# A change to a kernel

A Trainium2 kernel in raw Bass for eight cores. Each change is traced through the code before it is run; then its result is given, and at the end why.

## The inputs

From the reference program:

~~~python
kernel_name = 'mk_seq_preln_d2_jaxref_r8_130f69'
~~~

The reference program's inputs, by name, type and shape, before any split over the cores:

~~~text
L0_attn_x: float32 [2, 1024, 256]
L0_attn_wq: float32 [256, 256]
L0_attn_wk: float32 [256, 256]
L0_attn_wv: float32 [256, 256]
L0_attn_wo: float32 [256, 256]
L0_ffn_w1: float32 [682, 256]
L0_ffn_w3: float32 [682, 256]
L0_ffn_w2: float32 [256, 682]
L1_attn_Wq: float32 [256, 2048]
L1_attn_Wk: float32 [256, 512]
L1_attn_Wv: float32 [256, 512]
L1_attn_Wo: float32 [2048, 256]
L1_attn_bo: float32 [256]
L1_ffn_U: float32 [8, 256, 64]
L1_ffn_V: float32 [8, 64, 256]
L1_ffn_W1: float32 [256, 256]
L1_ffn_b1: float32 [256]
L1_ffn_W2: float32 [256, 8]
L1_ffn_b2: float32 [8]
~~~

## The kernel

This version passes the check below. Parts that the changes do not touch are left out, as marked.

~~~python
import concourse.bass as bass
from concourse import mybir
from contextlib import ExitStack
FP32 = mybir.dt.float32
FP32R = mybir.dt.float32r
BF16 = mybir.dt.bfloat16
ALU = mybir.AluOpType
ACT = mybir.ActivationFunctionType
AXIS = mybir.AxisListType
P = 128
BATCH, SEQ, DM = 2, 1024, 256
CORES = 8
SHARE = CORES // BATCH
TT = SEQ // P
NB = SEQ // P
OWN = SEQ // SHARE
OT = OWN // P
OB = P // SHARE
KC = DM // P
H0, HD0 = 16, 16
H1, G1, HD1 = 32, 8, 64
REP = H1 // G1
HID = int(2 * DM * 4 / 3)
HC = -(-HID // P)
EXPERTS, RANK = 8, 64
ER = EXPERTS * RANK // P
AUX = 6
# ... lines 28 to 30 left out
    def __init__(self, engine, semaphore, base=0):
        self.engine, self.semaphore, self.n, self.base = engine, semaphore, 0, base
# ... lines 33 to 36 left out
def row_norm(nc, ctx, name, tensors, x, tiles, xh, xl):
    rows = dict(zip(("stats", "mean_var", "var_eps", "std", "rstd"), tensors), xh=xh, xl=xl)
    for n in ("measured", "std_ready", "rstd_ready", "rows_ready", "turned", "high_ready", "low_ready"):
        rows[n] = ctx.enter_context(nc.semaphore(f"{name}_{n}"))
    per = min(4, tiles)
    return dict(rows, x=x, tiles=tiles, per=per, groups=tiles // per,
                slices=[slice(at, at + per) for at in range(0, tiles, per)])
def measure_rows(nc, dve, rows, t):
    group = t // rows["per"]
    tiles, mean_var = rows["slices"][group], rows["mean_var"]
    last = nc.vector.bn_stats(rows["stats"][:, t, :], rows["x"][:, t, :])
# ... lines 48 to 53 left out
        last = nc.vector.bn_aggr(mean_var[:, n, :], rows["stats"][:, n, :])
# ... lines 55 to 58 left out
def root_rows(nc, act, rows, group):
    tiles = rows["slices"][group]
    act.wait_ge(rows["measured"], 3 * group + 3)
    nc.scalar.activation(rows["std"][:, tiles], rows["var_eps"][:, tiles], ACT.Sqrt).then_inc(rows["std_ready"], 1)
def invert_rows(nc, dve, rows, group):
    tiles = rows["slices"][group]
    dve.wait_ge(rows["std_ready"], group + 1)
    nc.vector.reciprocal(rows["rstd"][:, tiles], rows["std"][:, tiles]).then_inc(rows["rstd_ready"], 1)
def normalise_rows(nc, dve, rows, group, xn):
    dve.wait_ge(rows["rstd_ready"], group + 1)
    for n, t in enumerate(range(rows["tiles"])[rows["slices"][group]]):
        last = nc.vector.tensor_scalar(xn[:, n, :], rows["x"][:, t, :], rows["mean_var"][:, t, 0:1],
                                       rows["rstd"][:, t:t + 1], ALU.subtract, ALU.mult)
    last.then_inc(rows["rows_ready"], 1)
def turn_rows(nc, pe, rows, group, xn, ident, banks):
    pe.wait_ge(rows["rows_ready"], group + 1)
# ... lines 75 to 77 left out
    last.then_inc(rows["turned"], 1)
def group_columns(rows, group):
    return slice(rows["per"] * P * group, rows["per"] * P * (group + 1))
def high_rows(nc, act, rows, group, banks):
    act.wait_ge(rows["turned"], group + 1)
    for c in range(KC):
        last = nc.scalar.activation(rows["xh"][:, c, group_columns(rows, group)], banks[:, c, 0:rows["per"] * P], ACT.Copy)
    last.then_inc(rows["high_ready"], 1)
def low_rows(nc, dve, rows, group, banks):
    cols = group_columns(rows, group)
    dve.wait_ge(rows["high_ready"], group + 1)
    for c in range(KC):
        last = nc.vector.tensor_tensor(rows["xl"][:, c, cols], banks[:, c, 0:rows["per"] * P], rows["xh"][:, c, cols],
                                       ALU.subtract)
    last.then_inc(rows["low_ready"], 1)
def split_weight(nc, pool, loaded, high_done, split, nth, raw, high, low):
    pool.wait_ge(loaded, 16)
    nc.gpsimd.tensor_copy(high, raw).then_inc(high_done, 1)
    pool.wait_ge(high_done, nth)
    nc.gpsimd.tensor_tensor(low, raw, high, ALU.subtract).then_inc(split, 1)
def three_pass(nc, out, pairs, low_wait=None):
    terms = [(a, bh) for (ah, al), (bh, bl) in pairs for a in (ah, al)]
    first_low = len(terms)
    terms += [(ah, bl) for (ah, al), (bh, bl) in pairs]
    for n, (a, b) in enumerate(terms):
        if n == first_low and low_wait:
            low_wait()
        last = nc.tensor.matmul(out, a, b, start=(n == 0), stop=(n == len(terms) - 1))
    return last
def layer0_attention(nc, rows, next_rows, x_dram, ident, masks_dram, psum, weight_parts, wq0, wk0, wv0, wo0, wo_sb, ternary, scales):
# ... lines 108 to 110 left out
    with ExitStack() as ctx:
        sb = lambda n, s, d=FP32: ctx.enter_context(nc.sbuf_tensor(f"a0_{n}", s, d))
        sem = lambda n: ctx.enter_context(nc.semaphore(f"a0_{n}"))
# ... lines 114 to 116 left out
        QUAD = 4
# ... lines 118 to 130 left out
        raw = [sb(f"raw{n}", [P, HC * DM]) for n in range(2)]
# ... lines 132 to 141 left out
        (ones_ready, summed, sign_steps, signs_done, edges_set) = map(sem, (
# ... lines 143 to 150 left out
        xh, xl = rows["xh"], rows["xl"]
# ... lines 152 to 159 left out
        (split_done, product, high_ready, low_done, values_copied, w_high, wo_in, masks_in, made, masks_made, cleared,
         zero_set, queries_zeroed, keys_zeroed) = map(sem, ("split", "product", "high_ready", "low_done", "values_copied", "w_high", "wo_in", "masks_in", "made",
                               "masks_made", "cleared", "zero_set", "queries_zeroed", "keys_zeroed"))
        def fetch(sp):
            for n, arrived in enumerate(x_in):
                tiles = slice(PIECE * n, PIECE * n + PIECE)
                sp.dma_start(rows["x"][:, tiles, :], x_dram[:, tiles, :]).then_inc(arrived, 16)
# ... lines 167 to 184 left out
        def prepare(pool):
# ... lines 186 to 199 left out
            for n, to in enumerate((mask_q, mask_k)):
                nc.gpsimd.tensor_copy(to[:, :], out_sb[:, n * P:n * P + P]).then_inc(masks_made, 1)
# ... lines 202 to 222 left out
        PROJ_BANKS, EARLY = 5, 10
        NORM_BANKS = [psum[:, 6:8, :], psum[:, 3:5, :]]
# ... lines 225 to 227 left out
        turned, copied, projected, added = map(sem, ("turned", "copied", "projected", "added"))
        (max_rows, values_ready, small_filled, small_free, scores_ready, exps_done, pvs_done, outs_copied,
         neg_ready, high_done, recip_done) = map(sem, (
# ... lines 231 to 239 left out
        SEGS = []
# ... lines 241 to 258 left out
        MAX_STEPS, TURN_STEP = 30, 32
        OUT_STEPS = (7, 12)
        ABS_STEPS, SCALE_STEPS = (1, 6, 24), (8, 14, 32)
        FIRST = [(n, "max", n, 0) for n in range(len(SEGS))] + [(len(SEGS), "turn", 0, 0)]
# ... lines 263 to 269 left out
        for quad in range(QUADS):
            steps = [[] for _ in STEPS]
            if quad + 1 < QUADS:
                own = [sum(many * (q1 - q0 + P) for _, _, many, q0, q1 in STEPS[:t + 1]) for t in range(MAX_STEPS)]
# ... lines 274 to 297 left out
        with nc.Block() as block:
            @block.sync
            def _(sp):
# ... lines 301 to 311 left out
                def put_max(quad):
                    sp.wait_ge(small_free, number["turn", 0, quad] + 1)
                    for row, part in ((MAX_ROW, max_high), (MAX_ROW + 1, max_low)):
                        sp.dma_start(q3[quad % 2][row:row + 1, :, :].rearrange("o h n -> o (h n)").bitcast(FP32),
                                     part[:, :].bitcast(FP32)).then_inc(max_rows, 16)
                def store(c, half):
                    cols = slice(512 * half, 512 * half + 512)
                    for w in range(2):
                        sp.wait_ge(low_done, PROJECTIONS.index((w, c, half)) + 1)
                        for part, tile in enumerate(dst[w]):
                            sp.dma_start(scratch[w][part, c, :, cols], tile[:, c, cols]).then_inc(stored[c][half], 16)
# ... lines 323 to 335 left out
                def load_ternary(n):
                    sp.dma_start(raw[n % 2][:, :], ternary[n][0].rearrange("p a b -> p (a b)")).then_inc(raw_in[n % 2], 16)
# ... lines 338 to 351 left out
            def _(pool):
# ... lines 353 to 368 left out
            def _(dve):
# ... lines 370 to 373 left out
                def take_signs(bank, n):
# ... lines 375 to 382 left out
                    signs = ternary[n][1]
# ... lines 384 to 386 left out
                    nc.vector.scalar_tensor_tensor(signs, raw[n % 2][:, :], half_scale[:, n:n + 1], signs.bitcast(FP32), ALU.is_gt,
                                                   ALU.subtract).then_inc(signs_done, 1)
                def small(n, kind, arg, quad):
                    bank = psum[:, small_bank(n), :]
# ... lines 391 to 408 left out
                    elif kind == "turn":
                        if quad > 0:
                            dve.wait_ge(max_rows, quad * 32)
                        nc.vector.tensor_copy(max_high[:, :], bank[0:QUAD * NB, 0:P]).then_inc(high_done, 1)
                        dve.wait_ge(high_done, quad + 1)
                        nc.vector.tensor_tensor(max_low[:, :], bank[0:QUAD * NB, 0:P], max_high[:, :],
                                                ALU.subtract).then_inc(small_free, 1)
                    else:
                        view = bank.rearrange("p (b h d) -> p b h d", b=4, h=QUAD)
                        nc.vector.reciprocal(recip[:, :, :], view[:, :, :, HD0]).then_inc(recip_done, 1)
                        dve.wait_ge(recip_done, 2 * quad + arg + 1)
                        slot, at = quad // PER_SLOT, QUAD * HD0 * (quad % PER_SLOT)
                        to = qh_flat[:, slot * SEQ + 512 * arg:slot * SEQ + 512 * arg + 512]
                        to = to.rearrange("p (b c) -> p b c", b=4)[:, :, at:at + QUAD * HD0]
# ... lines 423 to 426 left out
                def project(n):
# ... lines 428 to 432 left out
                    dve.wait_ge(high_ready, n + 1)
                    nc.vector.tensor_tensor(low[at].bitcast(FP32R), psum[:, n % PROJ_BANKS, :], high[at],
                                            ALU.subtract).then_inc(low_done, 1)
# ... lines 436 to 472 left out
            def _(act):
# ... lines 474 to 491 left out
                for n, (w, c, t) in enumerate(PROJECTIONS):
# ... lines 493 to 498 left out
                    else:
                        part = dst[w][0][:, c, 512 * t:512 * t + 512]
                        nc.scalar.activation(part.bitcast(FP32R), psum[:, n % PROJ_BANKS, :], ACT.Copy)\
                            .then_inc(high_ready, 1)
# ... lines 503 to 517 left out
                for t in range(TT):
                    if t == 1:
                        take_out_half(1)
                    act.wait_ge(turned, t + 1)
# ... lines 522 to 529 left out
            def _(pe):
                def small(n, kind, arg, quad):
                    bank = psum[:, small_bank(n), :]
                    if n >= RING:
                        pe.wait_ge(small_free, n + 1 - RING)
                    if kind == "max":
                        qb, h0, many, s, width = SEGS[arg]
                        if n == 0:
                            pe.wait_ge(masks_made, 2)
                            pe.wait_ge(rows["low_ready"], 2)
# ... lines 540 to 543 left out
                        for h in range(h0, h0 + many):
                            to = bank[:, (h - h0) * width:(h - h0) * width + width]
# ... lines 546 to 565 left out
                def scores(quad, t):
# ... lines 567 to 571 left out
                    for h in range(h0, h0 + many):
                        to = score_bank(n, many, q1 - q0)[:, h - h0, :]
# ... lines 574 to 591 left out
                def project(n):
# ... lines 593 to 595 left out
                    pe.wait_ge(rows["low_ready"], 1 + (t if w < 2 else t // 4))
# ... lines 597 to 603 left out
                    if n == 3:
                        pe.wait_ge(rows["low_ready"], 2)
                    bank = psum[:, n % PROJ_BANKS, :]
# ... lines 607 to 609 left out
                    else:
                        bank, cols = bank[:, 0:DM], slice(t * P, (t + 1) * P)
                        pairs = [((xh[:, k, cols], xl[:, k, cols]), (wh[w][:, k, :], wl[w][:, k, :])) for k in range(KC)]
                    three_pass(nc, bank, pairs).then_inc(product, 1)
# ... lines 614 to 639 left out
                def turn(t):
# ... lines 641 to 643 left out
                    for c in range(KC):
                        last = nc.tensor.transpose(psum[:, t % 2, c * P:c * P + P], qh[:, c, t * P:t * P + P],
                                                   ident[:, :])
                    last.then_inc(turned, 1)
                pe.wait_ge(wo_in, 16)
                turn(0)
                for t in range(TT):
# ... lines 651 to 655 left out
                    for c in range(KC):
                        last = nc.tensor.matmul(psum[:, 2 + t % 2, 0:DM], turned_sb[:, t % 2, c * P:c * P + P],
                                                wo_sb[:, c, :], start=(c == 0), stop=(c == KC - 1))
                    last.then_inc(projected, 1)
                    if t == 0:
                        small(*LAST_OUTS[1])
# ... lines 662 to 668 stand in the diff
        sem = lambda n: ctx.enter_context(nc.semaphore(f"f0_{n}"))
        xh, xl = rows["xh"], rows["xl"]
        scale_out = scales[:, 3:4]
        xn = sb("xn", [P, TT // 2, DM])
        gate = sb("gate", [P, 2, 512])
        zeros = sb("zeros", [P, P], FP32R)
        hidden_h, hidden_l = sb("hidden_h", [P, HC, 512], FP32R), sb("hidden_l", [P, HC, 512], FP32R)
        zeros_set = sem("zeros_set")
        (scale_ready, up_ready, gates_done, products_done, high_done, hidden_done, downs_done, out_ready,
         added) = map(sem, ("scale_ready", "up_ready", "gates_done", "products_done",
# ... lines 679 to 682 left out
        NORM_BANKS = psum[:, 6:8, :]
        NORM_ROOT, NORM_TURN = 2, 5
        SECOND_TURN = 1
        with nc.Block() as block:
            @block.sync
            def _(sp):
                fetch_more(sp)
                store_more(sp)
            @block.gpsimd
            def _(pool):
                prepare_more(pool)
            @block.vector
            def _(dve):
# ... lines 696 to 698 left out
                nc.vector.tensor_tensor(scale_out, scales[:, 1:2], scales[:, 2:3], ALU.mult).then_inc(scale_ready, 1)
# ... lines 700 to 710 left out
                for i in range(BLOCKS):
                    for c in range(HC):
# ... lines 713 to 724 left out
                        if i == 0 and c == SECOND_TURN:
                            low_rows(nc, dve, rows, 1, NORM_BANKS)
                        if i + 1 == BLOCKS and c == NORM_ROOT:
                            invert_rows(nc, dve, next_rows, 0)
                            normalise_rows(nc, dve, next_rows, 0, xn)
                        if i + 1 == BLOCKS and c == NORM_TURN:
                            low_rows(nc, dve, next_rows, 0, NORM_BANKS)
            @block.scalar
            def _(act):
                root_rows(nc, act, rows, 1)
                for i in range(BLOCKS):
                    for c in range(HC):
                        n = i * HC + c
                        act.wait_ge(up_ready, 2 * n + 1)
                        nc.scalar.activation(gate[:, c % 2, :], psum[:, UP[0] + c % 2, :], ACT.Silu,
                                             scale=scales[:, 0:1]).then_inc(gates_done, 1)
                        act.wait_ge(products_done, n + 1)
                        if i > 0:
                            if c + 1 < HC:
                                act.wait_ge(downs_done, (HC - 1) * (i - 1) + c + 1)
                            else:
                                act.wait_ge(out_ready, 4 * i)
# ... lines 747 to 756 stand in the diff
                def up(i, c, w):
                    n = i * HC + c
                    if n >= 2:
                        if w == 0:
                            pe.wait_ge(gates_done, n - 1)
                        else:
                            pe.wait_ge(hidden_done, n - 1)
                    terms = [(k, part) for k in range(KC) for part in (xh, xl)]
                    for m, (k, part) in enumerate(terms):
                        last = nc.tensor.matmul(psum[:, UP[w] + c % 2, :], signs[w][:, k, c * P:c * P + P],
                                                part[:, k, i * 512:i * 512 + 512], start=(m == 0),
                                                stop=(m == len(terms) - 1))
                    last.then_inc(up_ready, 1)
                def down(i, c):
                    pe.wait_ge(hidden_done, i * HC + c + 1)
                    if c == 0:
# ... lines 773 to 775 left out
                        for t in range(0, 4, 2):
                            both = signs[2][:, 0:2, :].rearrange("p c n -> p (c n)")
                            nc.tensor.matmul(out_pair(t), zeros[:, :], both, start=True, stop=False)
                    for t in range(4):
                        for n, part in enumerate((hidden_h, hidden_l)):
                            last = nc.tensor.matmul(out_bank(t), part[:, c, t * P:t * P + P], signs[2][:, c, :], start=False,
# ... lines 782 to 786 left out
                for i in range(BLOCKS):
                    for c in range(HC):
                        n = i * HC + c
                        if n == SECOND_TURN + 1:
                            turn_rows(nc, pe, rows, 1, xn, ident, NORM_BANKS)
                        if i > 0 and c == 0:
                            pe.wait_ge(rows["low_ready"], 2)
                        up(i, c, 0)
                        if n >= 2:
                            down((n - 2) // HC, (n - 2) % HC)
                        up(i, c, 1)
                        if i + 1 == BLOCKS and c == NORM_TURN:
# ... lines 799 to 805 stand in the diff
    CHUNKS = [(0,), (1,), (2,), (3,), (4, 5), (6, 7)]
    NS = len(CHUNKS)
    STEPS = G1 * NS
    chunk_of = {kb: c for c, chunk in enumerate(CHUNKS) for kb in chunk}
    at_block = [REP * sum(width(b) for b in range(kb)) for kb in range(NB + 1)]
    blocks_upto = lambda c: CHUNKS[c][-1] + 1
    with ExitStack() as ctx:
# ... lines 813 to 818 stand in the diff
        values = sb("values", [P, NB, G1 * HD1])
        HOME = [slice(HD1 * a, HD1 * a + HD1) for a in range(2)]
        AWAY = HOME[::-1]
        probs = [arena[:, at_block[NB] * n:at_block[NB] * (n + 1)] for n in range(2)]
        straight, swapped = sb("straight", [P, 2, 512]), sb("swapped", [P, 2, 512])
        high = {kind: sb(f"{kind}_high", [P, 512], FP32R) for kind in "qk"}
        low = {kind: sb(f"{kind}_low", [P, 512], FP32R) for kind in "qk"}
        TURN = 32
        turned, recip = sb("turned", [P, 2 * OWN]), sb("recip", [P, 2 * OWN // TURN])
        table_loaded = sb("table_loaded", [P, 1])
        context = [sb(f"context{n}", [P, 2, OWN]) for n in range(2)]
        ones = sb("ones", [P, HD1])
        spare = lambda n: arena[:, at_block[NB] + TT * DM + 512 * n:at_block[NB] + TT * DM + 512 * (n + 1)]
        early_parts = {("k", 0, 1): (spare(0), spare(1)), ("q", 1): (spare(2), spare(3))}
        aux_in, key_aux_in, zeros_in = map(sem, ("aux_in", "key_aux_in", "zeros_in"))
        wo_in = [sem(f"wo_in{n}") for n in range(2)]
        def load_wo(sp, g):
            sp.dma_start(wo_sb[:, g % 2, :, :], wo1[g, :, :, :]).then_inc(wo_in[g % 2], 16)
        def load_aux(sp, g):
            at = AWAY[g % 2].start
            sp.dma_start(queries[g % 2][at:at + AUX, 1, :, :, :].bitcast(FP32).rearrange("r p a n -> r (p a n)"),
                         aux[AUX * g:AUX * g + AUX, :]).then_inc(aux_in, 16)
        taken, biased, completed = map(sem, ("taken", "biased", "completed"))
        expert_in = [sem(f"expert_in{n}") for n in range(len(expert_weights))]
        def fetch(sp):
            key_rows = aux[G1 * AUX:G1 * AUX + HD1, :]
            for n in range(2):
                for a in range(2):
                    sp.dma_start(keys_la[n][a][AWAY[a], :].bitcast(FP32), key_rows).then_inc(key_aux_in, 16)
                sp.dma_start(queries[n][AWAY[n].start + AUX:AWAY[n].stop, 1, :, :, :].bitcast(FP32)
                             .rearrange("r p a n -> r (p a n)"), key_rows[AUX:HD1, :]).then_inc(zeros_in, 16)
                load_aux(sp, n)
        (value_filled, values_done, item_filled, scores_ready, tanhs_done, exps_done, masks_done,
         mixes_done, adds_done, recip_done, context_done, wo_added, rotated, roped, summed, high_done, split_done,
         placed, setup) = map(sem, (
# ... lines 854 to 875 left out
        FIRST = [("k", 0, 0), ("q", 0), ("k", 0, 1), ("q", 1)]
# ... lines 877 to 899 left out
        def chunk(s):
            c = CHUNKS[s % NS]
            return probs[(s // NS) % 2][:, at_block[c[0]]:at_block[c[-1] + 1]]
        def table(it, t):
            if it[0] == "k":
                return t[:, 512 * it[2]:512 * it[2] + 512]
            own_cols = t[:, :].rearrange("p (b r) -> p b r", r=P)[:, :, 0:OB]
# ... lines 907 to 911 left out
        def place_keys(sp, pair, half):
# ... lines 913 to 918 left out
            move = lambda to, of: sp.dma_start(to.bitcast(FP32), of.bitcast(FP32)).then_inc(keys_in[half], 16)
# ... lines 920 to 929 left out
        def copy_keys(act):
# ... lines 931 to 933 left out
            for a in range(2):
                nc.scalar.activation(keys_hh[0][a][HOME[a], 0:512], hi[HOME[a], :], ACT.Copy).then_inc(placed, 1)
            act.wait_ge(split_done, r + 1)
            for a in range(2):
                nc.scalar.activation(keys_la[0][a][HOME[a], 0:512], lo[HOME[a], :], ACT.Copy).then_inc(placed, 1)
# ... lines 939 to 954 left out
        def copy_queries(act):
# ... lines 956 to 958 left out
            for part in range(2):
                nc.scalar.activation(queries[0][HOME[0], part, :, 0, :], hi[HOME[0], :, :], ACT.Copy).then_inc(placed, 1)
            act.wait_ge(split_done, r + 1)
            nc.scalar.activation(queries[0][HOME[1], 0, :, 1, :], lo[HOME[1], :, :], ACT.Copy).then_inc(placed, 1)
        with nc.Block() as block:
            @block.sync
            def _(sp):
# ... lines 966 to 968 left out
                for t in range(TT):
# ... lines 970 to 972 left out
                    sp.dma_start(own[own_rows, t // SHARE, :], x[0:OB, t, :]).then_inc(taken, 16)
# ... lines 974 to 977 left out
                for g in range(G1):
# ... lines 979 to 981 left out
                    if g == 3:
                        sp.wait_ge(taken, 16 * TT)
                        sp.wait_ge(rows["rows_ready"], 2)
                        for (raw, of, _), arrived in zip(expert_weights, expert_in):
                            sp.dma_start(raw, of).then_inc(arrived, 16)
# ... lines 987 to 992 left out
            def _(pool):
# ... lines 994 to 1000 left out
                for s in range(STEPS):
                    for kb in CHUNKS[s % NS]:
                        pool.wait_ge(exps_done, s + 1)
                        part = prob(s, kb).rearrange("k p a n -> k (p a) n")[:, :, 0:OB]
# ... lines 1005 to 1018 left out
            def _(act):
                def tanh(s):
# ... lines 1021 to 1028 left out
                    if len(CHUNKS[c]) == 1:
                        n = 2 * width(CHUNKS[c][0])
                        scores = psum[:, SLOT(s) // 512:SLOT(s) // 512 + 2, 0:n]
                        to = chunk(s).rearrange("k (b n) -> k b n", b=2)
                    else:
                        to = chunk(s)
                        scores = flat[:, SLOT(s):SLOT(s) + to.shape[1]]
                    nc.scalar.activation(to, scores, ACT.Tanh, scale=1.0 / (30.0 * HD1 ** 0.5)).then_inc(tanhs_done, 1)
# ... lines 1037 to 1042 stand in the diff
                    if t == TT // 2:
                        copy_keys(act)
                    if t == TT // 2 + 1:
                        copy_queries(act)
                    if t == TT - 1:
                        tanh(0)
                    act.wait_ge(value_filled, t + 1)
                    nc.scalar.activation(values[:, t, :], psum[:, VALUE_BANK(t), :], ACT.Copy).then_inc(values_done, 1)
                for s in range(ROUNDS):
                    if s + 1 < STEPS:
                        tanh(s + 1)
                    if s < STEPS:
                        act.wait_ge(tanhs_done, s + 1)
                        nc.scalar.activation(chunk(s), chunk(s), ACT.Exp, scale=30.0).then_inc(exps_done, 1)
                    if 0 <= s - SPLIT_FROM < len(splits):
                        n, k = splits[s - SPLIT_FROM]
                        raw, _, (hi, _) = expert_weights[n]
                        if k == 0:
                            act.wait_ge(expert_in[n], 16)
                        nc.scalar.activation(hi[:, k, :], raw[:, k, :], ACT.Copy).then_inc(expert_high, 1)
                root_rows(nc, act, next_rows, 0)
            @block.vector
            def _(dve):
                def rotate(it):
# ... lines 1067 to 1070 left out
                    bank = psum[:, item_bank(n), :]
# ... lines 1072 to 1075 left out
                def split(it):
                    r, kind = nth_rope[it], it[0]
                    mine = [i for i in ropes if i[0] == kind]
# ... lines 1079 to 1089 left out
                    elif kind == "k" and before >= 2:
                        _, pair, half = mine[before - 1] if before > 2 else mine[0]
# ... lines 1092 to 1097 left out
                    nc.vector.tensor_tensor(lo.bitcast(FP32R), straight[:, r % 2, :], hi.bitcast(FP32),
                                            ALU.subtract).then_inc(split_done, 1)
                def add_up(s):
                    g, c = divmod(s, NS)
                    for kb in CHUNKS[c]:
# ... lines 1103 to 1110 left out
                        to = prob(s, 0)[:, :, :, OB * kb:OWN]
                        to, of = (v.rearrange("k p a n -> k (p a) n") for v in (to, prob(s, kb)))
                        nc.vector.tensor_tensor(to, to, of, ALU.add).then_inc(adds_done, 1)
                def normalise(g, t=None):
# ... lines 1115 to 1118 left out
                    wide = cols.stop - cols.start
                    at = 2 * cols.start
                    mine, columns = turned[:, at:at + 2 * wide], recip[:, at // TURN:(at + 2 * wide) // TURN]
# ... lines 1122 to 1124 left out
                    nc.vector.transpose(mine, psum[:, item_bank(n), 0:2 * wide]).then_inc(recip_done, 1)
                    dve.wait_ge(recip_done, done + 1)
                    nc.vector.reciprocal(columns, mine.rearrange("p (b c) -> p b c", c=TURN)[:, :, 0]).then_inc(recip_done, 1)
# ... lines 1128 to 1137 left out
                def add_output(g, t=None):
# ... lines 1139 to 1146 left out
                    nc.vector.tensor_tensor(own[:, tiles, :], share, own[:, tiles, :], ALU.add).then_inc(wo_added, 1)
# ... lines 1148 to 1169 left out
                for t in range(OT):
                    nc.vector.tensor_tensor(own[:, t, :], own[:, t, :], bias[:, :], ALU.add).then_inc(biased, 1)
# ... lines 1172 to 1181 left out
                            normalise(*it[1:])
                        else:
                            add_output(*it[1:])
                for t in range(OT):
                    dve.wait_ge(wo_added, LAST + t + 1)
                    measure_rows(nc, dve, next_rows, t)
# ... lines 1188 to 1194 stand in the diff
                    if n >= 2 and it not in late_banks:
                        pe.wait_ge(*freed(n - 2))
# ... lines 1197 to 1206 stand in the diff
                        last = three_pass(nc, bank, [((wk_parts[0][:, k, m], wk_parts[1][:, k, m]),
                                                      (xh[:, k, cols], xl[:, k, cols])) for k in range(KC)])
                    elif kind == "den":
                        g = it[1]
                        if g == 0:
# ... lines 1212 to 1215 left out
                        wide = P if it in late_banks else OWN
                        to = bank[:, 0:2 * wide].rearrange("d (p n) -> d p n", p=2)
                        late_blocks = range(LATE_BLOCK, NB) if it in late_banks else []
                        blocks = [kb for kb in late_blocks if OB * kb < first + wide] + [0]
                        for kb in blocks:
                            if kb == 0:
                                pe.wait_ge(adds_done, ADDS * g + (ADDS if g < LAST else LATE_BLOCK - 1))
                            at = max(first, OB * kb)
                            for a in range(2):
                                of = prob(NS * g, kb)[:, :, a, at - OB * kb:first + wide - OB * kb]
                                last = nc.tensor.matmul(to[HOME[a], :, at - first:wide], ones[:, :], of,
# ... lines 1227 to 1243 left out
                def scores(s):
# ... lines 1245 to 1256 left out
                    for kb in CHUNKS[c]:
# ... lines 1258 to 1260 left out
                        if len(CHUNKS[c]) == 1:
                            parts = [(flat[:, at + 512 * p:at + 512 * p + 2 * n], q[:, :, p, :, :]) for p in range(2)]
                        else:
                            parts = [(flat[:, at:at + REP * n], q.rearrange("r w p a n -> r w (p a) n"))]
# ... lines 1265 to 1272 left out
                def mix(s):
# ... lines 1274 to 1279 left out
                    for kb in CHUNKS[c]:
                        for a in range(2):
                            out = psum[HD1 * a:HD1 * a + HD1, OUT(g), :].rearrange("d (p n) -> d p n", p=2)
                            last = nc.tensor.matmul(out[:, :, OB * kb:OWN], values[:, kb, HD1 * g:HD1 * g + HD1],
                                                    prob(s, kb)[:, :, a, :], start=(kb == 0), stop=(kb == NB - 1))
                    last.then_inc(mixes_done, 1)
                def value(t):
# ... lines 1287 to 1289 left out
                    three_pass(nc, psum[:, VALUE_BANK(t), :], [((xh[:, k, cols], xl[:, k, cols]), (wv_parts[0][:, k, :], wv_parts[1][:, k, :]))
                                                       for k in range(KC)]).then_inc(value_filled, 1)
                k0, q0, k1, q1 = FIRST
                item(k0)
                for t in range(TT // 2 - 1):
# ... lines 1295 to 1302 stand in the diff
                    value(t)
                pe.wait_ge(values_done, TT // 2)
                pe.wait_ge(key_aux_in, 64)
                pe.wait_ge(zeros_in, 32)
                scores(0)
# ... lines 1308 to 1317 left out
def expert_ffn(nc, rows, ident, psum, w1_parts, gate_sb, v_parts, u, select_sb, out):
    x = rows["x"]
    with ExitStack() as ctx:
        sb = lambda n, s, d=FP32: ctx.enter_context(nc.sbuf_tensor(f"f1_{n}", s, d))
        sem = lambda n: ctx.enter_context(nc.semaphore(f"f1_{n}"))
        xh, xl = rows["xh"], rows["xl"]
# ... lines 1324 to 1333 left out
        (v_seq, hidden_ready, hidden_done, vx_ready, vx_copied, logits_ready, shifted, exps_done,
         turned, alpha_split, shares_done, spread, mixed_done, out_ready, added, stored) = map(sem, (
# ... lines 1336 to 1340 left out
        NORM_BANKS = psum[:, 6:8, :]
        with nc.Block() as block:
            @block.sync
            def _(sp):
# ... lines 1345 to 1350 left out
            def _(dve):
# ... lines 1352 to 1365 left out
                nc.vector.tensor_tensor(logits[:, :, :], logits[:, :, :],
                                        top[:, :].unsqueeze(2).broadcast_to([P, OT, EXPERTS]),
                                        ALU.subtract).then_inc(shifted, 1)
                dve.wait_ge(turned, 1)
                dve.wait_ge(v_seq, SETUP)
                v.link(nc.vector.tensor_copy(alpha_h[0:EXPERTS, :], psum[0:EXPERTS, 7, 0:OWN]))
                nc.vector.tensor_tensor(alpha_l[0:EXPERTS, :], psum[0:EXPERTS, 7, 0:OWN], alpha_h[0:EXPERTS, :],
                                        ALU.subtract).then_inc(alpha_split, 1)
# ... lines 1374 to 1389 left out
            def _(act):
                high_rows(nc, act, rows, 0, NORM_BANKS)
                def copy_vx(c):
                    act.wait_ge(vx_ready, c + 1)
                    nc.scalar.activation(vx[:, c, :], psum[:, 2 + c, 0:OWN], ACT.Copy).then_inc(vx_copied, 1)
# ... lines 1395 to 1400 left out
            def _(pe):
# ... lines 1402 to 1404 left out
                pe.wait_ge(rows["high_ready"], 1)
# ... lines 1406 to 1409 left out
                pe.wait_ge(rows["low_ready"], 1)
# ... lines 1411 to 1448 left out
                last.then_inc(turned, 1)
# ... lines 1450 to 1459 left out
def constants(share):
    import numpy as np
    def parts(v):
        out, rest = [], np.asarray(v, np.float64)
        for _ in range(3):
# ... lines 1465 to 1477 left out
    aux = np.zeros((G1, AUX, REP, OWN), np.float32)
    for h in range(H1):
        for n, part in enumerate(parts(slopes[h] * own_position) + parts(slopes[h] * np.ones(OWN))):
# ... lines 1481 to 1495 left out
def build(nc, a, out):
    with ExitStack() as ctx:
        sb = lambda n, s, d=FP32: ctx.enter_context(nc.sbuf_tensor(n, s, d))
        psum = ctx.enter_context(nc.psum_tensor("psum", [P, 8, 512], FP32))
        own = sb("own", [P, OT, DM])
        ident = sb("ident", [P, P])
        x = sb("rows", [P, TT, DM])
        queries = [sb(f"queries{n}", [P, 2, 2, 2, OWN], FP32R) for n in range(2)]
        keys_la_all = sb("keys_la", [P, 2, 2, SEQ], FP32R)
        keys_la = [[keys_la_all[:, n, half, :] for half in range(2)] for n in range(2)]
        signs_flat = [queries[n][:, :, :, :, :].rearrange("r w p a n -> r (w p a n)")[:, 0:HC * DM] for n in range(2)]
        signs_flat.append(keys_la_all[:, :, :, :].rearrange("r n a s -> r (n a s)")[:, 0:HC * DM])
        scales = sb("scales", [P, 4])
        ternary = [(a[n], flat) for n, flat in zip(("w1", "w3", "w2"), signs_flat)]
        signs = [signs_flat[0].rearrange("p (k n) -> p k n", k=KC), signs_flat[1].rearrange("p (k n) -> p k n", k=KC),
# ... lines 1511 to 1513 left out
        xh, xl = sb("xh", [P, KC, SEQ], FP32R), sb("xl", [P, KC, SEQ], FP32R)
        norms = [row_norm(nc, ctx, f"norm{n}", stats, x, TT, xh, xl) for n in range(3)]
        norms.append(row_norm(nc, ctx, "norm3", stats, own, OT, xh[:, :, 0:OWN], xl[:, :, 0:OWN]))
        weight_parts = [queries[n][:, :, :, :, :].rearrange("r w p a n -> r (w p a n)") for n in range(2)]
        layer0_attention(nc, norms[0], norms[1], a["x"], ident, (a["mask_q"], a["mask_k"]), psum, weight_parts, a["wq0"], a["wk0"], a["wv0"],
                         a["wo0"], own[:, :, :], ternary, scales)
# ... lines 1520 to 1537 stand in the diff
            aux_dram = nc.dram_tensor("aux_scratch", [AUX_ROWS, SEQ], FP32).ap()
            gate_sb = (lsb("gate_b1", [P, KC])[:, :], lsb("gate_w2", [P, KC, EXPERTS])[:, :, :],
                       lsb("gate_b2", [P, EXPERTS])[:, :])
# ... lines 1541 to 1548 stand in the diff
                for raw, of, _, arrived in todo:
                    sp.dma_start(raw, of).then_inc(arrived, 16)
# ... lines 1551 to 1585 stand in the diff
                        for n in range(2)]
            v_parts = [t.rearrange("p (k n) -> p k n", k=KC) for t in keys_la[0]]
            select = keys_hh[0][1][:, 0:ER * P].rearrange("p (c n) -> p c n", c=ER)
            raw_at = lambda at, k, n: x_flat[:, at:at + k * n].rearrange("p (k n) -> p k n", k=k)
# ... lines 1590 to 1596 stand in the diff
    import numpy as np
    import concourse.bacc as bacc
    from concourse.bass_utils import run_bass_kernel_spmd
    def rows(w):
        w = np.ascontiguousarray(w)
        return np.ascontiguousarray(w.reshape(-1, P, w.shape[1]).transpose(1, 0, 2))
    i = {k: np.asarray(v) for k, v in inputs.items()}
    shared = {
# ... lines 1605 to 1609 left out
        "wq1": rows(i["L1_attn_Wq"]), "wk1": rows(i["L1_attn_Wk"]), "wv1": rows(i["L1_attn_Wv"]),
        "wo1": np.ascontiguousarray(i["L1_attn_Wo"].reshape(G1, 2, P, DM).transpose(0, 2, 1, 3)),
# ... lines 1612 to 1618 left out
    for core in range(CORES):
# ... lines 1620 to 1628 left out
    for core in range(CORES):
# ... lines 1630 to 1632 left out
~~~

## The check

Each version is built for the chip and then run in the instruction-level simulator with its race detector on. The run must end, and the outputs must be finite and agree with the reference within bounds. A version can fail by a data race, a semaphore race, a deadlock, NaN or inf, wrong values, a read of memory that it has not written, or a refusal by the build. The simulator fills memory that was never written with NaN and refuses most reads of bytes that still belong to an earlier tile. The race detector takes semaphore waits and drains, with what follows from them, as order. Queue order serves between TensorE's matmuls and transposes, except in the row-tile case below; on another engine it does not order a compute instruction's write after an earlier compute instruction's read, whatever the distance. It also counts as data races, when nothing orders them, two engines on one PSUM bank and 32-partition quadrant, reads included; two matmuls from different row tiles of one tiling mode into one bank and quadrant; and two Pool instructions in which different Q7 cores both read or both write the same 16 partitions, the cores being counted from each operand's start partition. A wait on an engine's compute instruction covers its earlier compute instructions. Most reads of SBUF or PSUM bytes last written under another tensor's name are refused, padding included.

## Change 1, to the kernel above

~~~diff
--- before.py
+++ after.py
@@ -662,7 +662,7 @@
                     if t == FIRST_NORM + 2:
                         turn_rows(nc, pe, next_rows, 0, next_xn, ident, NORM_BANKS[0])
                 keep_warm(WARM // 2)
-def ternary_ffn(nc, rows, next_rows, ident, psum, signs, scales, out_bank, out_pair, fetch_more, store_more, prepare_more, round_more):
+def ternary_ffn(nc, rows, next_rows, ident, psum, signs, scales, out_bank, out_pair, fetch_more, store_more, prepare_more, keep_own):
     x = rows["x"]
     with ExitStack() as ctx:
         sb = lambda n, s, d=FP32: ctx.enter_context(nc.sbuf_tensor(f"f0_{n}", s, d))
@@ -747,10 +747,10 @@
                         nc.scalar.activation(hidden_h[:, c, :], psum[:, UP[1] + c % 2, :], ACT.Copy).then_inc(high_done, 1)
                         if n == SECOND_TURN:
                             high_rows(nc, act, rows, 1, NORM_BANKS)
-                        round_more(act, n)
                         if i + 1 == BLOCKS and c == NORM_ROOT:
                             root_rows(nc, act, next_rows, 0)
                         if i + 1 == BLOCKS and c == NORM_TURN:
+                            keep_own(act, next_rows, 0, NORM_BANKS)
                             high_rows(nc, act, next_rows, 0, NORM_BANKS)
             @block.tensor
             def _(pe):
@@ -799,7 +799,7 @@
                             turn_rows(nc, pe, next_rows, 0, xn, ident, NORM_BANKS)
                 down(BLOCKS - 1, HC - 2)
                 down(BLOCKS - 1, HC - 1)
-def layer1_attention(nc, rows, next_rows, own, ident, psum, arena, queries, keys_hh, keys_la, wv_parts, wk_parts, wq_parts, wo1, bias, aux, scales, out_bank,
+def layer1_attention(nc, rows, next_rows, own, ident, psum, arena, queries, keys_hh, keys_la, wv_parts, wk_parts, query_side, wo1, bias, aux, scales, out_bank,
                      keep, cos_sb, sin_sb, expert_weights):
     x = rows["x"]
     width = lambda kb: OWN - OB * kb
@@ -813,6 +813,7 @@
         sb = lambda n, s, d=FP32: ctx.enter_context(nc.sbuf_tensor(f"a1_{n}", s, d))
         sem = lambda n: ctx.enter_context(nc.semaphore(f"a1_{n}"))
         xh, xl = rows["xh"], rows["xl"]
+        wq_sb, own_t, own_kept, keep_own = query_side
         xn = arena[:, at_block[NB]:at_block[NB] + TT // 2 * DM].rearrange("p (t d) -> p t d", t=TT // 2)
         NORM_BANKS = psum[:, 4:6, :]
         wo_sb = sb("wo", [P, 2, 2, DM])
@@ -1037,6 +1038,7 @@
                 root_rows(nc, act, rows, 1)
                 for t in range(TT):
                     if t == TT // 2 - 1:
+                        keep_own(act, rows, 1, NORM_BANKS)
                         high_rows(nc, act, rows, 1, NORM_BANKS)
                         act.wait_ge(rows["std_ready"], 2)
                         nc.scalar.activation(table_loaded[:, :], rows["std"][:, 0:1], ACT.Tanh)
@@ -1188,7 +1190,6 @@
                 invert_rows(nc, dve, next_rows, 0)
             @block.tensor
             def _(pe):
-                own_cols = lambda part, k: part[:, k, :].rearrange("p (b r) -> p b r", r=P)[:, :, 0:OB]
                 def item(it):
                     n, kind = number[it], it[0]
                     bank = psum[:, item_bank(n), :]
@@ -1197,10 +1198,9 @@
                     if kind == "q":
                         for p in range(2):
                             m = slice((2 * it[1] + p) * P, (2 * it[1] + p) * P + P)
-                            low_wait = (lambda: pe.wait_ge(rows["low_ready"], 2)) if it == FIRST[1] and p == 0 else None
-                            last = three_pass(nc, bank[:, p * OWN:p * OWN + OWN],
-                                              [((wq_parts[0][:, k, m], wq_parts[1][:, k, m]),
-                                                (own_cols(xh, k), own_cols(xl, k))) for k in range(KC)], low_wait)
+                            for k in range(KC):
+                                last = nc.tensor.matmul(bank[:, p * OWN:p * OWN + OWN], wq_sb[:, k, m], own_t[:, k, :],
+                                                        start=(k == 0), stop=(k == KC - 1))
                     elif kind == "k":
                         m = slice(it[1] * P, it[1] * P + P)
                         cols = slice(512 * it[2], 512 * it[2] + 512)
@@ -1295,8 +1295,9 @@
                     value(t)
                 turn_rows(nc, pe, rows, 1, xn, ident, NORM_BANKS)
                 value(TT // 2 - 1)
-                pe.wait_ge(rows["high_ready"], 2)
+                pe.wait_ge(own_kept, 2 * KC)
                 item(q0)
+                pe.wait_ge(rows["low_ready"], 2)
                 item(k1)
                 item(q1)
                 for t in range(TT // 2, TT - 1):
@@ -1520,18 +1521,17 @@
         with ExitStack() as layer1:
             lsb = lambda n, s, d=FP32: layer1.enter_context(nc.sbuf_tensor(n, s, d))
             lsem = lambda n: layer1.enter_context(nc.semaphore(n))
-            wq_parts = [lsb(f"wq_{n}", [P, KC, H1 * HD1], FP32R) for n in "hl"]
+            wq_sb, own_t = lsb("wq", [P, KC, H1 * HD1]), lsb("own_t", [P, KC, OWN])
             wk_parts = [lsb(f"wk_{n}", [P, KC, G1 * HD1], FP32R) for n in "hl"]
             keys_hh = [[lsb(f"keys_hh{n}{half}", [P, SEQ], FP32R) for half in range(2)] for n in range(2)]
             arena = lsb("arena", [P, 2 * REP * sum(OWN - OB * kb for kb in range(NB))])
             def view(t, at, columns):
                 return t[:, KC * at:KC * (at + columns)].rearrange("p (k n) -> p k n", k=KC)
-            wide, broad = H1 * HD1, G1 * HD1
+            broad = G1 * HD1
             wv_parts = [view(t, 0, broad) for t in keys_hh[1]]
             todo = [(view(arena, 0, broad), a["wv1"], wv_parts, lsem("wv_loaded")),
-                    (view(arena, broad, broad), a["wk1"], [t[:, :, :] for t in wk_parts], lsem("wk_loaded")),
-                    (view(arena, 2 * broad, wide), a["wq1"], [t[:, :, :] for t in wq_parts], lsem("wq_loaded"))]
-            aux_at = KC * (2 * broad + wide)
+                    (view(arena, broad, broad), a["wk1"], [t[:, :, :] for t in wk_parts], lsem("wk_loaded"))]
+            aux_at = KC * 2 * broad
             AUX_ROWS = G1 * AUX + HD1
             aux_raw = arena[0:AUX_ROWS, aux_at:aux_at + SEQ]
             aux_r = keys_hh[0][0][0:AUX_ROWS, :]
@@ -1541,8 +1541,8 @@
             gate_dram = a["e_b1"], a["e_w2"], a["e_b2"].partition_broadcast(P)
             cos_sb, sin_sb = lsb("cos", [P, SEQ]), lsb("sin", [P, SEQ])
             keep, bias = lsb("keep_sb", [P, OB]), lsb("bias", [P, DM])
-            last_high, w_high, w_split, aux_loaded, aux_rounded, aux_stored, tables = map(lsem, (
-                "last_high", "w_high", "w_split", "aux_loaded", "aux_rounded", "aux_stored", "tables"))
+            w_high, w_split, aux_loaded, aux_rounded, aux_stored, tables, own_kept = map(lsem, (
+                "w_high", "w_split", "aux_loaded", "aux_rounded", "aux_stored", "tables", "own_kept"))
             def fetch_more(sp):
                 sp.dma_start(aux_raw[0:G1 * AUX, :], a["aux"]).then_inc(aux_loaded, 16)
                 sp.dma_start(aux_raw[G1 * AUX:AUX_ROWS, :], a["key_aux"]).then_inc(aux_loaded, 16)
@@ -1551,35 +1551,29 @@
                 for to, of in ((cos_sb, a["cosines"]), (sin_sb, a["sines"]), (keep, a["keep"]),
                                (bias, a["bo1"].partition_broadcast(P))):
                     sp.dma_start(to[:, :], of).then_inc(tables, 16)
+                sp.dma_start(wq_sb[:, :, :], a["wq1"]).then_inc(tables, 16)
                 for to, of in zip(gate_sb, gate_dram):
                     sp.dma_start(to, of).then_inc(tables, 16)
             def store_more(sp):
                 sp.wait_ge(aux_rounded, 1)
                 sp.dma_start(aux_dram, aux_r.bitcast(FP32)).then_inc(aux_stored, 16)
                 sp.wait_ge(aux_stored, 16)
-                sp.wait_ge(tables, 112)
-            last_raw, _, last_parts, last_in = todo[-1]
-            PIECES, FIRST_PIECE = 4, 4
-            piece = lambda t, n: t[:, :, wide // PIECES * n:wide // PIECES * (n + 1)]
-            def round_more(act, chunk):
-                n = chunk - FIRST_PIECE
-                if n == 0:
-                    act.wait_ge(last_in, 16)
-                if 0 <= n < PIECES:
-                    nc.scalar.activation(piece(last_parts[0], n), piece(last_raw, n), ACT.Copy).then_inc(last_high, 1)
+                sp.wait_ge(tables, 128)
             def prepare_more(pool):
                 pool.wait_ge(aux_loaded, 32)
                 nc.gpsimd.tensor_copy(aux_r, aux_raw).then_inc(aux_rounded, 1)
-                for n, (raw, _, parts, arrived) in enumerate(todo[:-1]):
+                for n, (raw, _, parts, arrived) in enumerate(todo):
                     split_weight(nc, pool, arrived, w_high, w_split, n + 1, raw, *parts)
-                pool.wait_ge(last_in, 16)
-                for n in range(PIECES):
-                    pool.wait_ge(last_high, n + 1)
-                    nc.gpsimd.tensor_tensor(piece(last_parts[1], n), piece(last_raw, n), piece(last_parts[0], n), ALU.subtract)\
-                        .then_inc(w_split, 1)
             out_pair = lambda t: psum[:, 4 + t // 2, 0:2 * DM]
             out_bank = lambda t: out_pair(t)[:, DM * (t % 2):DM * (t % 2) + DM]
-            ternary_ffn(nc, norms[1], norms[2], ident, psum, signs, scales, out_bank, out_pair, fetch_more, store_more, prepare_more, round_more)
+            def keep_own(act, rows, group, banks):
+                half = OWN // 2
+                act.wait_ge(rows["turned"], group + 1)
+                for k in range(KC):
+                    mine = banks[:, k, :].rearrange("p (b r) -> p b r", r=P)[:, :, 0:OB]
+                    to = own_t[:, k, half * group:half * group + half].rearrange("p (b r) -> p b r", r=OB)
+                    nc.scalar.activation(to, mine, ACT.Copy).then_inc(own_kept, 1)
+            ternary_ffn(nc, norms[1], norms[2], ident, psum, signs, scales, out_bank, out_pair, fetch_more, store_more, prepare_more, keep_own)
             x_flat = x[:, :, :].rearrange("p t d -> p (t d)")
             ranks = ER * P
             w1_parts = [keys_hh[0][0][:, n * KC * DM:(n + 1) * KC * DM].rearrange("p (k n) -> p k n", k=KC)
@@ -1590,7 +1584,7 @@
             expert_weights = [(raw_at(0, KC, DM), a["e_w1"], w1_parts),
                               (raw_at(KC * DM, KC, ranks), a["e_vt"], v_parts),
                               (raw_at(KC * (DM + ranks), ER, P), a["select"], (select, None))]
-            layer1_attention(nc, norms[2], norms[3], own, ident, psum, arena, queries, keys_hh, keys_la, wv_parts, wk_parts, wq_parts,
+            layer1_attention(nc, norms[2], norms[3], own, ident, psum, arena, queries, keys_hh, keys_la, wv_parts, wk_parts, (wq_sb, own_t, own_kept, keep_own),
                              a["wo1"], bias, aux_dram, scales, out_bank, keep, cos_sb, sin_sb, expert_weights)
             expert_ffn(nc, norms[3], ident, psum, w1_parts, gate_sb, v_parts, a["e_u"], select, out)
 def kernel(**inputs):
~~~

### Trace

1. Hunks in order.
- `ternary_ffn` takes `keep_own` in place of `round_more`.
- ACT loop of `ternary_ffn`: `round_more(act, n)` goes; `keep_own(act, next_rows, 0, NORM_BANKS)` is added at `NORM_TURN`, reading PSUM banks 6 and 7.
- `layer1_attention` takes `query_side`, unpacked into `wq_sb, own_t, own_kept, keep_own`.
- ACT in layer 1 gets `keep_own(act, rows, 1, NORM_BANKS)` at t = 3, on banks 4 and 5.
- PE `item`: `own_cols` goes; "q" becomes two FP32 matmuls per p instead of a three-pass FP32R product.
- PE start: `high_ready` ≥ 2 becomes `own_kept` ≥ 4, and `low_ready` ≥ 2 moves after `item(q0)`.
- `build`: `wq_parts` becomes `wq_sb` and `own_t`; `todo` loses its third entry; `aux_at` moves; `tables` waits for 128; the piecewise rounding goes; `keep_own` is defined.

2. Space and names. The old `wq_parts` took 2 × 2 × 2048 × 4 = 32768 bytes a partition. The new pair takes 16384 + 2 × 256 × 4 = 18432 bytes, so 14336 bytes are freed. Semaphores: `last_high` and `wq_loaded` go, `own_kept` comes. The removed `wide` was used by `piece`, `aux_at` and the third `todo` entry, all removed or rewritten. `last_in`, `last_parts` and `piece` have no printed use left.

3. Arena layout. `view(arena, 0, 512)` covers columns 0..1023, `view(arena, 512, 512)` covers 1024..2047. `aux_at = KC * 2 * broad` = 2 × 2 × 512 = 2048, so `aux_raw` covers 2048..3071 on 8·6 + 64 = 112 partitions. The arena has 2·4·1152 = 9216 columns. There is no overlap. Layer 1's `xn` at 4608..5631 is written by `normalise_rows` before the transposes read it.

4. Is `wq_sb` loaded before PE reads it? `sp.dma_start(wq_sb[:, :, :], a["wq1"]).then_inc(tables, 16)` writes all of [128, 2, 2048]; `rows(i["L1_attn_Wq"])` gives the same shape. Increments of `tables`: cosines, sines, keep and bias make 4, wq makes 5, three gate loads make 8, so 128. `sp.wait_ge(tables, 128)` is the whole total, so no partial arrival can satisfy it. SP holds this wait inside the `ternary_ffn` block, and layer 1 opens its own `nc.Block()` after it; the cosine table, loaded and waited for in the same way, takes the same route to its readers. The load is ordered.

5. Does removing `round_more` drop a needed wait? It carried `last_in` ≥ 16 on ACT, and the Pool part carried `last_in` and `last_high`; all guarded only the raw wq, its high part and its low part, which no longer exist. Pool now runs `split_weight` for n = 0, 1 with `w_high` thresholds 1 and 2, matching its two increments. No printed line waits for `w_split`, so its lower total strands nobody.

6. `keep_own` shapes. `banks[:, k, :]` is [128, 512]; with r = 128 it becomes [128, 4, 128], cut to [128, 4, 32]. The target `own_t[:, k, 128*group : 128*group + 128]` becomes [128, 4, 32]. Group 0 fills columns 0..127 for k = 0, 1; group 1 fills 128..255. Block b lands at 32·b, the order in which the old `own_cols` walked eight blocks of xh. Every element is written under the name `own_t`. An ACT read of PSUM into FP32 SBUF is legal, with equal shapes on both sides.

7. `keep_own` in the FFN. HID = 682, so HC = 6, and `NORM_TURN` = 5 is the last c. PE issues `up(1, 5, 0)`, a down, `up(1, 5, 1)`, then `turn_rows` of `norms[2]` group 0. ACT at that trip has done the gate and `hidden_h` copies, then waits `turned` ≥ 1. Could PE need something behind that ACT wait? `turn_rows` waits only for `rows_ready` ≥ 1 in its first line, which DVE raises at c = 2; its middle lines are left out but unchanged. The remaining downs need `hidden_done`, whose ACT input `high_done` precedes `keep_own`. No cycle appears.

8. Bank conflict there: DVE `low_rows` reads banks 6 and 7 after `high_ready` ≥ 1. That increment sits on the last `high_rows` activation, behind `keep_own` on the same engine, and a wait on it covers the earlier reads. PE's write ended before `turned`. So ACT and DVE never read a bank together.

9. `keep_own` in layer 1. PE runs `item(k0)`, values 0..2, `turn_rows` group 1, `value(3)`, then waits `own_kept` ≥ 4. ACT copies values 0..2, then at t = 3 waits `turned` ≥ 2, which PE issued before its own wait. `own_kept` stands at 2 from the FFN and reaches 4 here. All four increments are ACT's, so 4 means both groups are complete.

10. Now q0 can start while ACT's `high_rows` still reads banks 4 and 5. Does q0's bank lie there? `item_bank` is left out. The old q0 started after `high_ready` ≥ 2, with `low_wait` only before the terms using xl. Its first matmuls could therefore meet DVE's `low_rows` reading banks 4 and 5 in the passing, race-checked version. So q0's bank is outside these two. The earlier start also skips no other ACT read: between the two increments ACT performs only `high_rows`, and value copies 0..2 lie before `own_kept` = 4.

11. k1 reads xh and xl columns 512..1023. `pe.wait_ge(rows["low_ready"], 2)` now stands just before `item(k1)`; DVE raised it after waiting for `high_ready` ≥ 2, so xh is ordered too. q1 and values 4..7 follow on PE. The waits removed from within q0 are all recovered for the readers that still need xh or xl.

12. Operands of the new matmul: stationary `wq_sb[:, k, m]` is [128, 128] FP32, moving `own_t[:, k, :]` is [128, 256] FP32, output 256 columns inside one bank. The layer-0 output projection also uses plain FP32 operands. Accumulation: for p = 0, k = 0 starts and k = 1 stops; p = 1 then starts in the same bank. The Trainium skill's PSUM page says a first matmul clears written bits over the whole bank, not data; group p = 0 is already complete, so nothing is lost. `last` is the final k of p = 1, as the later increment needs.

13. Values: `own_t` is a copy of the transposed normalised rows, of which xh + xl was the split. FP32 times full wq replaces a product that dropped the low·low term, so accuracy should not fall. Later q items read `own_t` and `wq_sb`, which no printed line overwrites.

14. Weighing: no fault was found. The riskiest new access is q0's PSUM write running beside `high_rows`; the old `low_wait` placement in step 10 shows its bank is separate. The riskiest SBUF read, `own_t`, is closed by `pe.wait_ge(own_kept, 2 * KC)`. The forecast is that the check should pass.

Verdict before the run: it passes the check (chance of passing: 90 in 100).

### Result

The version passed the check. It also gave the right result on a Trainium2 chip.

## Why change 1 passed

A near version failed with a data race:

~~~text
PsumBankConflict: PSUM bank conflict (core 0): DVE READ(psum) and the earlier Activation READ(psum) both use PSUM bank 6, partitions 0-31, and nothing orders them: the earlier instruction is Activation instruction #223 and engine DVE is only synchronized with Activation instructions through #222.
Prior Instruction I-2949 : ACT Activation out=[dt.float32@own_t_set:[[512, 128], [1, 128]]] in=[dt.float32@psum_set+3072:[[4096, 128], [128, 4], [1, 32]], 0, 1, 0] func=ActivationFunctionType.Copy  update:S[own_kept]++1
[cut]
~~~

From that version to this one:

~~~diff
--- before.py
+++ after.py
@@ -751,6 +751,6 @@
                             root_rows(nc, act, next_rows, 0)
                         if i + 1 == BLOCKS and c == NORM_TURN:
+                            keep_own(act, next_rows, 0, NORM_BANKS)
                             high_rows(nc, act, next_rows, 0, NORM_BANKS)
-                            keep_own(act, 0, NORM_BANKS)
             @block.tensor
             def _(pe):
@@ -1039,6 +1039,6 @@
                 for t in range(TT):
                     if t == TT // 2 - 1:
+                        keep_own(act, rows, 1, NORM_BANKS)
                         high_rows(nc, act, rows, 1, NORM_BANKS)
-                        keep_own(act, 1, NORM_BANKS)
                         act.wait_ge(rows["std_ready"], 2)
                         nc.scalar.activation(table_loaded[:, :], rows["std"][:, 0:1], ACT.Tanh)
@@ -1567,6 +1567,7 @@
             out_pair = lambda t: psum[:, 4 + t // 2, 0:2 * DM]
             out_bank = lambda t: out_pair(t)[:, DM * (t % 2):DM * (t % 2) + DM]
-            def keep_own(act, group, banks):
+            def keep_own(act, rows, group, banks):
                 half = OWN // 2
+                act.wait_ge(rows["turned"], group + 1)
                 for k in range(KC):
                     mine = banks[:, k, :].rearrange("p (b r) -> p b r", r=P)[:, :, 0:OB]
~~~

The change adds a third reader of the transposed rows' banks, and its place among the others is the weak point. `low_rows` on DVE starts on `dve.wait_ge(rows["high_ready"], group + 1)`, and `high_rows` raises that on its last activation. Here `keep_own(act, next_rows, 0, NORM_BANKS)` precedes `high_rows`, so the wait also covers its two ACT reads, because by the check's rule a wait on an engine's compute instruction covers its earlier compute instructions. Being first, it needs its own `act.wait_ge(rows["turned"], group + 1)` against the PE writes, and has it.

In the near version the call stood after `high_rows`, as the diff shows. In the message the Activation reads `psum_set+3072`, which is 6 × 512, bank 6, and writes `own_t`. It is #223, while DVE was synchronised only through #222, likely the `high_rows` activation that raises `high_ready`. Nothing then kept DVE's read of bank 6 apart from it. The call in layer 1 had the same order on banks 4 and 5; no run names that pair.

The PSUM page makes this a hardware rule too: ScalarE and VectorE reads of one bank and quadrant collide. The near version on a chip: not run.

The trace in hindsight. The forecast was right. Step 8 decided it: `high_ready` rises "behind `keep_own` on the same engine", the very order that the near version lacked. Among the numbers that hold: 14336 bytes freed, `aux_at` 2048, 128 from eight loads, `own_kept` 2 + 2 = 4.

Step 10 placed q0's bank outside banks 4 and 5 without the left-out `item_bank`, from `low_wait` standing only before the xl terms in the passing kernel. Step 12's "plain FP32 operands" rests for `turned_sb` on a left-out declaration, step 5 on printed lines for `w_split`, and step 7 on left-out lines of `turn_rows`. The pass settles these for the simulator; the chip gave right values. Step 14 ranked q0's write above the `keep_own` and `low_rows` pair, where the near version broke.

To carry over. When a second ACT reader of a PSUM bank is added beside a step that signals DVE to read the same bank, check that DVE's wait covers it, as it does when the reader stands before the signalling instruction, and that a wait for the PE write stands ahead of it on ACT.
